# Embedding gather moved to two tile buffers, with the GpSimd prefetch waits and the TensorE tile loop reworked to match

A Trainium2 kernel in raw Bass, reviewed for correctness before it was run.

## The reference

~~~python
import numpy as np
import jax
import jax.numpy as jnp
def _softmax(x, axis=-1):
    return jax.nn.softmax(x, axis=axis)
def _gelu(x):
    return jax.nn.gelu(x, approximate=True)
def _silu(x):
    return jax.nn.silu(x)
def _sigmoid(x):
    return jax.nn.sigmoid(x)
def _layernorm(x, axis=-1, eps=1e-05):
    m = jnp.mean(x, axis=axis, keepdims=True)
    v = jnp.var(x, axis=axis, keepdims=True)
    return (x - m) / jnp.sqrt(v + eps)
def _scatter_add(tgt, idx, src, axis=0):
    return tgt.at[idx].add(src)
def _segment_sum(src, seg, n):
    return jax.ops.segment_sum(src, seg, n)
kernel_name = 'mk_rec_standalone_d1_rec_r8_21c91a'
def setup_inputs(seed: int=0):
    np.random.seed(seed)
    _w = jnp.asarray
    def _rec_inputs():
        import jax
        import jax.numpy as jnp
        _rk = jax.random.key(seed)
        r_dense = -0.00338568 + 1.0005 * jax.random.normal(jax.random.fold_in(_rk, 1), (512, 13), jnp.float32)
        r_sparse_idx = jnp.stack([jax.random.randint(jax.random.fold_in(jax.random.fold_in(_rk, 2), 0), (512,), 2, 12500, jnp.int32), jax.random.randint(jax.random.fold_in(jax.random.fold_in(_rk, 2), 1), (512,), 1, 99999, jnp.int32), jax.random.randint(jax.random.fold_in(jax.random.fold_in(_rk, 2), 2), (512,), 0, 12500, jnp.int32), jax.random.randint(jax.random.fold_in(jax.random.fold_in(_rk, 2), 3), (512,), 5, 12500, jnp.int32), jax.random.randint(jax.random.fold_in(jax.random.fold_in(_rk, 2), 4), (512,), 20, 99993, jnp.int32), jax.random.randint(jax.random.fold_in(jax.random.fold_in(_rk, 2), 5), (512,), 0, 99993, jnp.int32), jax.random.randint(jax.random.fold_in(jax.random.fold_in(_rk, 2), 6), (512,), 2, 99999, jnp.int32), jax.random.randint(jax.random.fold_in(jax.random.fold_in(_rk, 2), 7), (512,), 2, 99995, jnp.int32), jax.random.randint(jax.random.fold_in(jax.random.fold_in(_rk, 2), 8), (512,), 0, 99999, jnp.int32), jax.random.randint(jax.random.fold_in(jax.random.fold_in(_rk, 2), 9), (512,), 2, 99986, jnp.int32), jax.random.randint(jax.random.fold_in(jax.random.fold_in(_rk, 2), 10), (512,), 4, 99999, jnp.int32), jax.random.randint(jax.random.fold_in(jax.random.fold_in(_rk, 2), 11), (512,), 15, 99999, jnp.int32), jax.random.randint(jax.random.fold_in(jax.random.fold_in(_rk, 2), 12), (512,), 0, 99989, jnp.int32), jax.random.randint(jax.random.fold_in(jax.random.fold_in(_rk, 2), 13), (512,), 5, 99990, jnp.int32), jax.random.randint(jax.random.fold_in(jax.random.fold_in(_rk, 2), 14), (512,), 2, 99996, jnp.int32), jax.random.randint(jax.random.fold_in(jax.random.fold_in(_rk, 2), 15), (512,), 3, 99994, jnp.int32), jax.random.randint(jax.random.fold_in(jax.random.fold_in(_rk, 2), 16), (512,), 0, 99998, jnp.int32), jax.random.randint(jax.random.fold_in(jax.random.fold_in(_rk, 2), 17), (512,), 13, 99998, jnp.int32), jax.random.randint(jax.random.fold_in(jax.random.fold_in(_rk, 2), 18), (512,), 10, 12498, jnp.int32), jax.random.randint(jax.random.fold_in(jax.random.fold_in(_rk, 2), 19), (512,), 0, 99999, jnp.int32), jax.random.randint(jax.random.fold_in(jax.random.fold_in(_rk, 2), 20), (512,), 0, 99995, jnp.int32), jax.random.randint(jax.random.fold_in(jax.random.fold_in(_rk, 2), 21), (512,), 1, 99998, jnp.int32), jax.random.randint(jax.random.fold_in(jax.random.fold_in(_rk, 2), 22), (512,), 1, 99997, jnp.int32), jax.random.randint(jax.random.fold_in(jax.random.fold_in(_rk, 2), 23), (512,), 2, 99989, jnp.int32), jax.random.randint(jax.random.fold_in(jax.random.fold_in(_rk, 2), 24), (512,), 6, 12500, jnp.int32), jax.random.randint(jax.random.fold_in(jax.random.fold_in(_rk, 2), 25), (512,), 2, 99995, jnp.int32)], axis=1)
        return (r_dense, r_sparse_idx)
    r_dense, r_sparse_idx = _rec_inputs()
    def _L0_rec_setup():
        import jax, jax.numpy as jnp
        import numpy as np
        B, NF, D, V, NDENSE = (2048, 26, 64, 12500, 13)
        key = jax.random.key(seed)
        ks = jax.random.split(key, 16)
        s = 0.05
        return {'dense': jax.random.normal(ks[0], (B, NDENSE), jnp.float32), 'sparse_idx': jax.random.randint(ks[1], (B, NF), 0, V), 'emb_tables': jax.random.normal(ks[2], (NF, V, D), jnp.float32) * s, 'dw1': jax.random.normal(ks[3], (NDENSE, D), jnp.float32) * s, 'db1': jnp.zeros((D,), jnp.float32), 'dw2': jax.random.normal(ks[4], (D, D), jnp.float32) * s, 'db2': jnp.zeros((D,), jnp.float32), 'ow1': jax.random.normal(ks[5], ((NF + 1) * D + NF * (NF + 1) // 2, 512), jnp.float32) * s, 'ob1': jnp.zeros((512,), jnp.float32), 'ow2': jax.random.normal(ks[6], (512, 256), jnp.float32) * s, 'ob2': jnp.zeros((256,), jnp.float32), 'ow3': jax.random.normal(ks[7], (256, 128), jnp.float32) * s, 'ob3': jnp.zeros((128,), jnp.float32), 'ow4': jax.random.normal(ks[8], (128, 1), jnp.float32) * s, 'ob4': jnp.zeros((1,), jnp.float32)}
    _L0_rec_all = _L0_rec_setup()
    _L0_rec_in = {k: v for k, v in _L0_rec_all.items() if k in ('emb_tables', 'dw1', 'db1', 'dw2', 'db2', 'ow1', 'ob1', 'ow2', 'ob2', 'ow3', 'ob3', 'ow4', 'ob4')}
    del _L0_rec_all
    return {'r_dense': r_dense, 'r_sparse_idx': r_sparse_idx, 'L0_rec_emb_tables': _L0_rec_in['emb_tables'], 'L0_rec_dw1': _L0_rec_in['dw1'], 'L0_rec_db1': _L0_rec_in['db1'], 'L0_rec_dw2': _L0_rec_in['dw2'], 'L0_rec_db2': _L0_rec_in['db2'], 'L0_rec_ow1': _L0_rec_in['ow1'], 'L0_rec_ob1': _L0_rec_in['ob1'], 'L0_rec_ow2': _L0_rec_in['ow2'], 'L0_rec_ob2': _L0_rec_in['ob2'], 'L0_rec_ow3': _L0_rec_in['ow3'], 'L0_rec_ob3': _L0_rec_in['ob3'], 'L0_rec_ow4': _L0_rec_in['ow4'], 'L0_rec_ob4': _L0_rec_in['ob4']}
def reference(r_dense, r_sparse_idx, L0_rec_emb_tables, L0_rec_dw1, L0_rec_db1, L0_rec_dw2, L0_rec_db2, L0_rec_ow1, L0_rec_ob1, L0_rec_ow2, L0_rec_ob2, L0_rec_ow3, L0_rec_ob3, L0_rec_ow4, L0_rec_ob4):
    import jax
    import jax.numpy as jnp
    def _L0_rec_ref(dense, sparse_idx, emb_tables, dw1, db1, dw2, db2, ow1, ob1, ow2, ob2, ow3, ob3, ow4, ob4):
        import jax, jax.numpy as jnp
        import numpy as np
        B, NF, D, V, NDENSE = (2048, 26, 64, 12500, 13)
        h = jax.nn.relu(dense @ dw1 + db1)
        dense_emb = jax.nn.relu(h @ dw2 + db2)
        f_ids = jnp.arange(emb_tables.shape[0])[None, :]
        sparse_emb = emb_tables[f_ids, sparse_idx]
        emb = jnp.concatenate([dense_emb[:, None, :], sparse_emb], axis=1)
        inter = jnp.einsum('bfd,bgd->bfg', emb, emb)
        iu0, iu1 = jnp.triu_indices(emb.shape[1], k=1)
        pairs = inter[:, iu0, iu1]
        z = jnp.concatenate([emb.reshape(emb.shape[0], -1), pairs], axis=1)
        z = jax.nn.relu(z @ ow1 + ob1)
        z = jax.nn.relu(z @ ow2 + ob2)
        z = jax.nn.relu(z @ ow3 + ob3)
        return z @ ow4 + ob4
    y = _L0_rec_ref(r_dense, r_sparse_idx, L0_rec_emb_tables, L0_rec_dw1, L0_rec_db1, L0_rec_dw2, L0_rec_db2, L0_rec_ow1, L0_rec_ob1, L0_rec_ow2, L0_rec_ob2, L0_rec_ow3, L0_rec_ob3, L0_rec_ow4, L0_rec_ob4)
    return y
_drawn_inputs = setup_inputs
def setup_inputs(seed=0):
    import zlib
    import numpy as np
    out = dict(_drawn_inputs(seed))
    spreads = {'L0_rec_db1': (0.0, 0.1),
     'L0_rec_db2': (0.0, 0.1),
     'L0_rec_ob1': (0.0, 0.1),
     'L0_rec_ob2': (0.0, 0.1),
     'L0_rec_ob3': (0.0, 0.1)}
    factors = {}
    for name, (base, spread) in spreads.items():
        noise = np.random.default_rng([zlib.crc32(name.encode()), seed]).standard_normal(out[name].shape)
        drawn = base * np.exp(spread * noise) if base else spread * noise
        out[name] = jnp.asarray(drawn.astype(out[name].dtype))
    for name, factor in factors.items():
        out[name] = (out[name] * factor).astype(out[name].dtype)
    return out
~~~

## The kernel before

This version passed the check below.

~~~python
from contextlib import ExitStack
import concourse.bass as bass
from concourse import mybir
B = 512
NF = 26
V = 12500
D = 64
ND = 13
NE = NF + 1
H1, H2, H3 = 512, 256, 128
P = 128
TILES = B // P
FIELD_CHUNKS = NF // 2
QUAD = 32
SLOTS = 7
QUAD_SLOTS = [6, 6, 7, 7]
PLACES = 4 * SLOTS
DENSE_PLACE = SLOTS - 1
IDLE_PLACE = 2 * SLOTS - 1
SPARSE_PLACES = [SLOTS * q + s for q in range(4) for s in range(QUAD_SLOTS[q])]
ONES_ROW = PLACES
CHUNKS = FIELD_CHUNKS + SLOTS
W_FIRST = 4
W_GROUP = 2
W_GROUPS = CHUNKS // W_GROUP
W_RING = 5
BANK_FROM = [0, 72, P]
AHEAD = 5
LAYER2_AT = {9: (0, 1), 11: (2,)}
LAG = 2
FIRST, LAST = 0, TILES - 1
SPLIT_SLOTS = [(0, 1), (1, 4), (4, SLOTS)]
PARTS = len(SPLIT_SLOTS)
Z1_STEPS = [(0, 1), (1, 2), (2, 4)]
STEPS = len(Z1_STEPS)
LAYER2_STEPS = [[(0, 0)], [(0, 1), (1, 0), (1, 1)], [(0, 2), (0, 3), (1, 2), (1, 3)]]
DENSE_X, DENSE_W1, DENSE_W2, DENSE_B1, DENSE_B2 = 0, B, B + D, B + 2 * D, B + 2 * D + 1
DENSE_COLS = B + 2 * D + 2
IDENT, OW2, OW3 = 0, P, P + 4 * H2
OW4 = OW3 + 2 * H3
OB2, OB3, OB4 = OW4 + 1, OW4 + 3, OW4 + 4
SMALL_COLS = OW4 + 5
F32 = mybir.dt.float32
F32R = mybir.dt.float32r
I32 = mybir.dt.int32
ACT = mybir.ActivationFunctionType
ALU = mybir.AluOpType
def build(nc, idx, tables, dense_pack, small_pack, w1, out):
    with ExitStack() as ctx:
        def sb(name, shape, dt=F32):
            return ctx.enter_context(nc.sbuf_tensor(name, shape, dt))
        def ps(name, shape):
            return ctx.enter_context(nc.psum_tensor(name, shape, F32))
        def sem(name):
            return ctx.enter_context(nc.semaphore(name))
        idx_raw = sb("idx_raw", [P, TILES, NF], I32)
        idx_wrap = sb("idx_wrap", [P, TILES, NF], I32)
        idx_pos = sb("idx_pos", [P, TILES, NF], I32)
        table_base = sb("table_base", [P, TILES, NF], I32)
        rows = sb("rows", [P, TILES, NF], I32)
        gathered = sb("gathered", [P, NF, D])
        dense_sb = sb("dense_sb", [D, DENSE_COLS])
        small = sb("small", [P, SMALL_COLS])
        dense_h = sb("dense_h", [D, B])
        dense_emb = sb("dense_emb", [D, B])
        w_raw = sb("w_raw", [P, W_RING, W_GROUP, H1])
        w_hi = sb("w_hi", [P, CHUNKS, H1], F32R)
        w_lo = sb("w_lo", [P, CHUNKS, H1], F32R)
        emb = sb("emb", [P, P, PLACES])
        x_hi = sb("x_hi", [P, FIELD_CHUNKS, P], F32R)
        x_lo = sb("x_lo", [P, FIELD_CHUNKS, P], F32R)
        pairs = sb("pairs", [P, SLOTS, P])
        p_hi = sb("p_hi", [P, SLOTS, P], F32R)
        p_lo = sb("p_lo", [P, SLOTS, P], F32R)
        z1 = sb("z1", [P, H1])
        z1t = sb("z1t", [P, H1 // P, P])
        z2t = sb("z2t", [P, H2 // P, P])
        z3t = sb("z3t", [P, P])
        y = sb("y", [1, B])
        ident = small[:, IDENT:IDENT + P]
        ow2 = small[:, OW2:OW2 + 4 * H2].rearrange("p (k n) -> p k n", k=4)
        ow3 = small[:, OW3:OW3 + 2 * H3].rearrange("p (k n) -> p k n", k=2)
        ow4 = small[:, OW4:OW4 + 1]
        turned = [ps(f"turned{i}", [P, 512]) for i in range(2)]
        acc = ps("acc", [P, H1])
        inter = [ps(f"inter{i}", [P, 512]) for i in range(2)]
        bank_a, bank_b, bank_c = (ps(f"bank_{x}", [P, 512]) for x in "abc")
        dense_mm1, dense_mm2 = bank_a[0:D, :], bank_b[0:D, :]
        z1_turned = [bank_a[:, 0:P], bank_b[:, 0:P], bank_c[:, 0:2 * P]]
        z2_ps = [bank_a[:, 0:P], bank_b[:, 0:P]]
        z3_ps = inter[0][:, 0:P]
        y_ps = inter[1][0:1, 0:P]
        idx_in = sem("idx_in")
        later_idx_in = sem("later_idx_in")
        base_made = sem("base_made")
        idx_step = sem("idx_step")
        rows_ready = sem("rows_ready")
        rows_done = sem("rows_done")
        dense_in = sem("dense_in")
        small_in = sem("small_in")
        w_in = [sem(f"w_in{i}") for i in range(W_RING)]
        w_hi_done = sem("w_hi_done")
        w_lo_done = sem("w_lo_done")
        dense_mm = sem("dense_mm")
        dense_act = sem("dense_act")
        ones_set = sem("ones_set")
        chunk_in = [sem(f"chunk_in{c}") for c in range(FIELD_CHUNKS)]
        chunk_free = sem("chunk_free")
        x_hi_done = sem("x_hi_done")
        emb_done = sem("emb_done")
        pe_went_on = sem("pe_went_on")
        x_lo_done = sem("x_lo_done")
        dense_placed = sem("dense_placed")
        inter_done = sem("inter_done")
        moved_act = sem("moved_act")
        moved_dve = sem("moved_dve")
        p_hi_done = sem("p_hi_done")
        p_lo_done = sem("p_lo_done")
        acc_done = sem("acc_done")
        z1_done = sem("z1_done")
        z1_turn = sem("z1_turn")
        z1t_done = sem("z1t_done")
        z2_mm = sem("z2_mm")
        z2_act = sem("z2_act")
        z2_dve = sem("z2_dve")
        z3_mm = sem("z3_mm")
        z3_act = sem("z3_act")
        y_mm = sem("y_mm")
        y_done = sem("y_done")
        y_out = sem("y_out")
        block = ctx.enter_context(nc.Block())
        def place(s):
            return SPARSE_PLACES[s]
        def move(copy, k, quads):
            b0, b1 = BANK_FROM[k:k + 2]
            for j in quads:
                for q in range(4):
                    top = QUAD_SLOTS[q]
                    src = inter[k][QUAD * j:QUAD * j + PLACES, 0:(b1 - b0) // 4 * PLACES] \
                        .rearrange("p (n g) -> p n g", g=PLACES)[:, :, SLOTS * q:SLOTS * q + top]
                    dst = pairs[QUAD * q:QUAD * q + PLACES, 0:top, b0:b1] \
                        .rearrange("p s (n j) -> p n s j", j=4)[:, :, :, j]
                    last = copy(dst, src)
            return last
        @block.sync
        def _(sp):
            sp.dma_start(idx_raw[:, 0:1, :], idx[:, 0:1, :]).then_inc(idx_in, 16)
            sp.dma_start(idx_raw[:, 1:TILES, :], idx[:, 1:TILES, :]).then_inc(later_idx_in, 16)
            for g in range(W_GROUPS):
                if g >= W_RING:
                    sp.wait_ge(w_lo_done, g - W_RING + 1)
                sp.dma_start(w_raw[:, g % W_RING], w1[:, g * W_GROUP:(g + 1) * W_GROUP, :]) \
                  .then_inc(w_in[g % W_RING], 16)
            sp.wait_ge(y_done, TILES)
            sp.dma_start(out, y[:]).then_inc(y_out, 16)
            sp.wait_ge(y_out, 16)
        @block.gpsimd
        def _(pool):
            nc.gpsimd.iota(table_base[:], pattern=[[0, TILES], [V, NF]], base=0,
                           channel_multiplier=0).then_inc(base_made, 1)
            for t in range(TILES):
                pool.wait_ge(rows_ready if t == 0 else rows_done, 1)
                if t:
                    pool.wait_ge(chunk_free, (t + 1) * FIELD_CHUNKS)
                    pool.wait_ge(inter_done, 2 * t)
                for s in range(NF):
                    pool.indirect_dma_start(
                        out=gathered[:, s, :], out_offset=None, in_=tables,
                        in_offset=bass.IndirectOffsetOnAxis(ap=rows[:, t, s:s + 1], axis=0),
                    ).then_inc(chunk_in[s // 2], 16)
        @block.tensor
        def _(pe):
            pe.sem_inc(chunk_free, FIELD_CHUNKS)
            pe.wait_ge(dense_in, 16)
            nc.tensor.matmul(dense_mm1, dense_sb[0:ND, DENSE_W1:DENSE_W1 + D],
                             dense_sb[0:ND, DENSE_X:DENSE_X + B], start=True, stop=True).then_inc(dense_mm, 1)
            pe.wait_ge(dense_act, 1)
            nc.tensor.matmul(dense_mm2, dense_sb[:, DENSE_W2:DENSE_W2 + D],
                             dense_h[:], start=True, stop=True).then_inc(dense_mm, 1)
            pe.wait_ge(small_in, 16)
            def product_hi(hi, chunk, first=False):
                nc.tensor.matmul(acc[:], hi, w_hi[:, chunk, :], start=first, stop=False)
                nc.tensor.matmul(acc[:], hi, w_lo[:, chunk, :], start=False, stop=False)
            def product_lo(lo, chunk, last=False):
                return nc.tensor.matmul(acc[:], lo, w_hi[:, chunk, :], start=False, stop=last)
            def turn(t, c):
                pe.wait_ge(chunk_in[c], t * 32 + 32)
                if c >= 2:
                    pe.wait_ge(x_lo_done, t * FIELD_CHUNKS + c - 1)
                nc.tensor.transpose(turned[c % 2][:, 0:P], gathered[:, 2 * c:2 * c + 2, :]
                                    .rearrange("p f d -> p (f d)"), ident).then_inc(chunk_free, 1)
            def field_product(t, c):
                pe.wait_ge(x_lo_done, t * FIELD_CHUNKS + c + 1)
                product_hi(x_hi[:, c, :], c, first=(c == 0))
                product_lo(x_lo[:, c, :], c)
            def interactions(t):
                pe.wait_ge(emb_done, (t + 1) * NF)
                pe.wait_ge(dense_placed, t + 1)
                pe.sem_inc(pe_went_on, 1)
                for k in range(2):
                    for b in range(BANK_FROM[k], BANK_FROM[k + 1]):
                        j, n = b % 4, (b - BANK_FROM[k]) // 4
                        mm = nc.tensor.matmul(inter[k][QUAD * j:QUAD * j + PLACES, n * PLACES:(n + 1) * PLACES],
                                              emb[0:D, b, :], emb[0:D, b, :], start=True, stop=True)
                    mm.then_inc(inter_done, 1)
            def pair_product(t, part):
                pe.wait_ge(p_hi_done, t * PARTS + part + 1)
                for s in range(*SPLIT_SLOTS[part]):
                    product_hi(p_hi[:, s, :], FIELD_CHUNKS + s)
                pe.wait_ge(p_lo_done, t * PARTS + part + 1)
                for s in range(*SPLIT_SLOTS[part]):
                    mm = product_lo(p_lo[:, s, :], FIELD_CHUNKS + s, last=(s == SLOTS - 1))
                if part == PARTS - 1:
                    mm.then_inc(acc_done, 1)
            def z1_to_features(t):
                for step, (k0, k1) in enumerate(Z1_STEPS):
                    pe.wait_ge(z1_done, t * STEPS + step + 1)
                    for k in range(k0, k1):
                        mm = nc.tensor.transpose(z1_turned[step][:, (k - k0) * P:(k - k0 + 1) * P],
                                                 z1[:, k * P:(k + 1) * P], ident)
                    mm.then_inc(z1_turn, 1)
            def layer2(t, steps=range(STEPS)):
                for step in steps:
                    pe.wait_ge(z1t_done, t * STEPS + step + 1)
                    for m, k in LAYER2_STEPS[step]:
                        mm = nc.tensor.matmul(z2_ps[m], ow2[:, k, m * P:(m + 1) * P],
                                              z1t[:, k, :], start=(k == 0), stop=(k == H1 // P - 1))
                        if k == H1 // P - 1:
                            mm.then_inc(z2_mm, 1)
            def layer3(t):
                pe.wait_ge(z2_act, t + 1)
                nc.tensor.matmul(z3_ps, ow3[:, 0, :], z2t[:, 0, :], start=True, stop=False)
                pe.wait_ge(z2_dve, t + 1)
                nc.tensor.matmul(z3_ps, ow3[:, 1, :], z2t[:, 1, :], start=False, stop=True) \
                  .then_inc(z3_mm, 1)
            def layer4(t):
                pe.wait_ge(z3_act, t + 1)
                nc.tensor.matmul(y_ps, ow4, z3t[:], start=True, stop=True).then_inc(y_mm, 1)
            for c in range(AHEAD):
                turn(0, c)
            for c in range(AHEAD):
                pe.wait_ge(w_lo_done, c // W_GROUP + 1)
                field_product(0, c)
            pe.wait_ge(w_lo_done, W_GROUPS)
            def tile(t, first=False, last=False):
                for c in range(AHEAD, FIELD_CHUNKS):
                    turn(t, c)
                    if c - LAG >= AHEAD:
                        field_product(t, c - LAG)
                    if last and c in LAYER2_AT:
                        layer2(t - 1, LAYER2_AT[c])
                held = FIELD_CHUNKS - (2 if last else 1)
                for c in range(FIELD_CHUNKS - LAG, held):
                    field_product(t, c)
                interactions(t)
                for c in range(held, FIELD_CHUNKS):
                    field_product(t, c)
                if not first and not last:
                    layer2(t - 1)
                for part in range(PARTS):
                    if not last:
                        turn(t + 1, part)
                    pair_product(t, part)
                if not last:
                    turn(t + 1, PARTS)
                if not first:
                    layer3(t - 1)
                z1_to_features(t)
                if not last:
                    field_product(t + 1, 0)
                    for c in range(PARTS + 1, AHEAD):
                        turn(t + 1, c)
                    field_product(t + 1, 1)
                if not first:
                    layer4(t - 1)
                if not last:
                    for c in range(2, AHEAD):
                        field_product(t + 1, c)
            tile(FIRST, first=True)
            with pe.Fori(FIRST + 1, LAST) as t:
                tile(t)
            tile(LAST, last=True)
            layer2(LAST)
            layer3(LAST)
            layer4(LAST)
        @block.scalar
        def _(act):
            act.dma_start(dense_sb[:], dense_pack).then_inc(dense_in, 16)
            act.dma_start(small[:], small_pack).then_inc(small_in, 16)
            act.wait_ge(dense_in, 16)
            act.wait_ge(dense_mm, 1)
            nc.scalar.activation(dense_h[:], dense_mm1, ACT.Relu,
                                 bias=dense_sb[:, DENSE_B1:DENSE_B1 + 1]).then_inc(dense_act, 1)
            act.wait_ge(dense_mm, 2)
            nc.scalar.activation(dense_emb[:], dense_mm2, ACT.Relu,
                                 bias=dense_sb[:, DENSE_B2:DENSE_B2 + 1]).then_inc(dense_act, 1)
            def weights_hi(g):
                act.wait_ge(w_in[g % W_RING], 16 * (g // W_RING + 1))
                nc.scalar.activation(w_hi[:, g * W_GROUP:(g + 1) * W_GROUP, :], w_raw[:, g % W_RING],
                                     ACT.Copy).then_inc(w_hi_done, 1)
            for g in range(W_FIRST):
                weights_hi(g)
            act.wait_ge(small_in, 16)
            def keep(t, c):
                bank = turned[c % 2]
                act.wait_ge(chunk_free, t * FIELD_CHUNKS + FIELD_CHUNKS + c + 1)
                nc.scalar.activation(emb[:, :, place(2 * c)], bank[:, 0:P], ACT.Copy).then_inc(emb_done, 1)
                nc.scalar.activation(emb[0:D, :, place(2 * c + 1)], bank[D:P, 0:P], ACT.Copy) \
                  .then_inc(emb_done, 1)
                nc.scalar.activation(x_hi[:, c, :], bank[:, 0:P], ACT.Copy).then_inc(x_hi_done, 1)
            def dense_place(t):
                tile = bass.ds(t * P, P)
                nc.scalar.activation(emb[0:D, :, DENSE_PLACE], dense_emb[:, tile], ACT.Copy)
                nc.scalar.activation(pairs[0:D, SLOTS - 1, :], dense_emb[:, tile], ACT.Copy).then_inc(dense_placed, 1)
            def moves(t):
                for k in range(2):
                    act.wait_ge(inter_done, t * 2 + k + 1)
                    move(lambda dst, src: nc.scalar.activation(dst, src, ACT.Copy), k, (0, 1)) \
                        .then_inc(moved_act, 1)
                act.wait_ge(moved_act, t * 2 + 2)
                act.wait_ge(moved_dve, t * 2 + 2)
            def pairs_hi(part):
                slots = slice(*SPLIT_SLOTS[part])
                nc.scalar.activation(p_hi[:, slots, :], pairs[:, slots, :], ACT.Copy).then_inc(p_hi_done, 1)
            def z1_relu(t):
                act.wait_ge(acc_done, t + 1)
                for k0, k1 in Z1_STEPS:
                    nc.scalar.activation(z1[:, k0 * P:k1 * P], acc[:, k0 * P:k1 * P], ACT.Relu).then_inc(z1_done, 1)
            def z2_relu(t):
                act.wait_ge(z2_mm, t * 2 + 1)
                nc.scalar.activation(z2t[:, 0, :], z2_ps[0], ACT.Relu,
                                     bias=small[:, OB2:OB2 + 1]).then_inc(z2_act, 1)
            def z3_relu(t):
                act.wait_ge(z3_mm, t + 1)
                nc.scalar.activation(z3t[:], z3_ps, ACT.Relu,
                                     bias=small[:, OB3:OB3 + 1]).then_inc(z3_act, 1)
            def tile(t, first=False, last=False):
                for c in range(AHEAD, FIELD_CHUNKS):
                    keep(t, c)
                    if last and c == FIELD_CHUNKS - 1:
                        z2_relu(t - 1)
                moves(t)
                for part in range(PARTS):
                    pairs_hi(part)
                if not first and not last:
                    z2_relu(t - 1)
                if not last:
                    for c in range(PARTS):
                        keep(t + 1, c)
                z1_relu(t)
                if not first:
                    z3_relu(t - 1)
                if not last:
                    for c in range(PARTS, AHEAD):
                        keep(t + 1, c)
                    act.wait_ge(p_lo_done, (t + 1) * PARTS)
                    dense_place(t + 1)
            act.wait_ge(ones_set, 2)
            act.wait_ge(dense_act, 2)
            dense_place(FIRST)
            for c in range(AHEAD):
                keep(0, c)
            for g in range(W_FIRST, W_GROUPS):
                weights_hi(g)
            tile(FIRST, first=True)
            with act.Fori(FIRST + 1, LAST) as t:
                tile(t)
            tile(LAST, last=True)
            z2_relu(LAST)
            z3_relu(LAST)
        @block.vector
        def _(dve):
            dve.wait_ge(idx_in, 16)
            def row_numbers(n, tiles, to, done):
                nc.vector.tensor_scalar(idx_wrap[:, tiles, :], idx_raw[:, tiles, :], 0, V, ALU.is_lt, ALU.mult) \
                  .then_inc(idx_step, 1)
                dve.wait_ge(idx_step, n + 1)
                nc.vector.scalar_tensor_tensor(idx_pos[:, tiles, :], idx_raw[:, tiles, :], -V,
                                               idx_wrap[:, tiles, :], ALU.max, ALU.add).then_inc(idx_step, 1)
                dve.wait_ge(idx_step, n + 2)
                dve.wait_ge(base_made, 1)
                nc.vector.scalar_tensor_tensor(to, idx_pos[:, tiles, :], V - 1, table_base[:, tiles, :],
                                               ALU.min, ALU.add).then_inc(done, 1)
            row_numbers(0, slice(0, 1), rows[:, 0:1, :], rows_ready)
            dve.wait_ge(later_idx_in, 16)
            row_numbers(2, slice(1, TILES), rows[:, 1:TILES, :], rows_done)
            nc.vector.memset(pairs[:], 1.0).then_inc(ones_set, 1)
            nc.vector.memset(emb[:, :, IDLE_PLACE], 0.0).then_inc(ones_set, 1)
            def weights_lo(g):
                dve.wait_ge(w_hi_done, g + 1)
                chunks = slice(g * W_GROUP, (g + 1) * W_GROUP)
                nc.vector.tensor_tensor(w_lo[:, chunks, :], w_raw[:, g % W_RING], w_hi[:, chunks, :],
                                        ALU.subtract).then_inc(w_lo_done, 1)
            for g in range(W_FIRST):
                weights_lo(g)
            dve.wait_ge(small_in, 16)
            def split(t, c):
                dve.wait_ge(x_hi_done, t * FIELD_CHUNKS + c + 1)
                nc.vector.tensor_tensor(x_lo[:, c, :], turned[c % 2][:, 0:P], x_hi[:, c, :], ALU.subtract) \
                  .then_inc(x_lo_done, 1)
            def moves(t):
                for k in range(2):
                    dve.wait_ge(inter_done, t * 2 + k + 1)
                    move(nc.vector.tensor_copy, k, (2, 3)).then_inc(moved_dve, 1)
            def pairs_lo(t, part):
                dve.wait_ge(p_hi_done, t * PARTS + part + 1)
                slots = slice(*SPLIT_SLOTS[part])
                nc.vector.tensor_tensor(p_lo[:, slots, :], pairs[:, slots, :], p_hi[:, slots, :],
                                        ALU.subtract).then_inc(p_lo_done, 1)
            def z1_features(t):
                for step, (k0, k1) in enumerate(Z1_STEPS):
                    dve.wait_ge(z1_turn, t * STEPS + step + 1)
                    nc.vector.tensor_copy(z1t[:, k0:k1, :], z1_turned[step].rearrange("p (k b) -> p k b", b=P)) \
                      .then_inc(z1t_done, 1)
            def z2_relu(t):
                dve.wait_ge(z2_mm, t * 2 + 2)
                nc.vector.tensor_scalar(z2t[:, 1, :], z2_ps[1], small[:, OB2 + 1:OB2 + 2], 0.0,
                                        ALU.add, ALU.max).then_inc(z2_dve, 1)
            def outputs(t):
                dve.wait_ge(y_mm, t + 1)
                nc.vector.tensor_scalar(y[:, bass.ds(t * P, P)], y_ps, small[0:1, OB4:OB4 + 1], None,
                                        ALU.add).then_inc(y_done, 1)
            def tile(t, first=False, last=False):
                for c in range(AHEAD, FIELD_CHUNKS):
                    split(t, c)
                    if last and c == FIELD_CHUNKS - 1:
                        z2_relu(t - 1)
                moves(t)
                for part in range(PARTS):
                    pairs_lo(t, part)
                if not first and not last:
                    z2_relu(t - 1)
                if not last:
                    for c in range(PARTS):
                        split(t + 1, c)
                z1_features(t)
                if not last:
                    split(t + 1, PARTS)
                if not first:
                    outputs(t - 1)
                if not last:
                    for c in range(PARTS + 1, AHEAD):
                        split(t + 1, c)
            for c in range(AHEAD):
                split(0, c)
            for g in range(W_FIRST, W_GROUPS):
                weights_lo(g)
            tile(FIRST, first=True)
            with dve.Fori(FIRST + 1, LAST) as t:
                tile(t)
            tile(LAST, last=True)
            z2_relu(LAST)
            outputs(LAST)
def lay_out(inputs):
    import numpy as np
    def given(name):
        return np.asarray(inputs[name])
    ow1 = given("L0_rec_ow1")
    w1 = np.zeros((P, CHUNKS, H1), ow1.dtype)
    fields = ow1[D:NE * D].reshape(FIELD_CHUNKS, P, H1)
    w1[:, 0:FIELD_CHUNKS] = fields.transpose(1, 0, 2)
    places = [DENSE_PLACE, *SPARSE_PLACES]
    for g in range(1, NE):
        q, slot = divmod(places[g], SLOTS)
        for f in range(g):
            pair = NE * D + f * NE - f * (f + 1) // 2 + g - f - 1
            w1[QUAD * q + places[f], FIELD_CHUNKS + slot] = ow1[pair]
    w1[0:D, CHUNKS - 1] = ow1[0:D]
    w1[ONES_ROW, FIELD_CHUNKS] = given("L0_rec_ob1")
    dense_pack = np.zeros((D, DENSE_COLS), ow1.dtype)
    dense_pack[0:ND, DENSE_X:DENSE_X + B] = given("r_dense").T
    dense_pack[0:ND, DENSE_W1:DENSE_W1 + D] = given("L0_rec_dw1")
    dense_pack[:, DENSE_W2:DENSE_W2 + D] = given("L0_rec_dw2")
    dense_pack[:, DENSE_B1] = given("L0_rec_db1")
    dense_pack[:, DENSE_B2] = given("L0_rec_db2")
    small = np.zeros((P, SMALL_COLS), ow1.dtype)
    small[:, IDENT:IDENT + P] = np.eye(P, dtype=ow1.dtype)
    small[:, OW2:OW2 + 4 * H2] = given("L0_rec_ow2").reshape(4, P, H2).transpose(1, 0, 2).reshape(P, -1)
    small[:, OW3:OW3 + 2 * H3] = given("L0_rec_ow3").reshape(2, P, H3).transpose(1, 0, 2).reshape(P, -1)
    small[:, OW4:OW4 + 1] = given("L0_rec_ow4")
    small[:, OB2:OB2 + 2] = given("L0_rec_ob2").reshape(2, P).T
    small[:, OB3] = given("L0_rec_ob3")
    small[0, OB4] = given("L0_rec_ob4")[0]
    idx = given("r_sparse_idx").reshape(TILES, P, NF).transpose(1, 0, 2)
    return {
        "idx": np.ascontiguousarray(idx),
        "tables": given("L0_rec_emb_tables").reshape(NF * V, D),
        "dense_pack": dense_pack,
        "small_pack": small,
        "w1": w1,
    }
def kernel(**inputs):
    import concourse.bacc as bacc
    from concourse.bass_utils import run_bass_kernel_spmd
    nc = bacc.Bacc("TRN2", target_bir_lowering=False, num_devices=1)
    arrays = lay_out(inputs)
    args = [nc.dram_tensor(name, a.shape, mybir.dt.from_np(a.dtype), kind="ExternalInput").ap()
            for name, a in arrays.items()]
    out = nc.dram_tensor("out", (1, B), F32, kind="ExternalOutput").ap()
    build(nc, *args, out)
    got = run_bass_kernel_spmd(nc, [arrays], core_ids=[0])
    return got.results[0]["out"].reshape(B, 1)
~~~

## The change

The gather of embedding rows gets a second buffer, so that GpSimd can fetch tile t+1 while TensorE is still transposing tile t. GpSimd no longer waits for the previous tile's transposes and interactions. It waits only until tile t-2 has left the half it is about to overwrite, in two steps: eight chunks at slot 0 and all thirteen at slot 16. TensorE's middle tiles are unrolled in Python so that `t % 2` is a constant in the transpose's operand.

~~~diff
--- before.py
+++ after.py
@@ -24,8 +24,9 @@
 W_GROUP = 2
 W_GROUPS = CHUNKS // W_GROUP
 W_RING = 5
 BANK_FROM = [0, 72, P]
+FREE_AT = {0: 8, 16: FIELD_CHUNKS}
 AHEAD = 5
 LAYER2_AT = {9: (0, 1), 11: (2,)}
 LAG = 2
 FIRST, LAST = 0, TILES - 1
@@ -57,9 +58,9 @@
         idx_wrap = sb("idx_wrap", [P, TILES, NF], I32)
         idx_pos = sb("idx_pos", [P, TILES, NF], I32)
         table_base = sb("table_base", [P, TILES, NF], I32)
         rows = sb("rows", [P, TILES, NF], I32)
-        gathered = sb("gathered", [P, NF, D])
+        gathered = sb("gathered", [P, 2, NF, D])
         dense_sb = sb("dense_sb", [D, DENSE_COLS])
         small = sb("small", [P, SMALL_COLS])
         dense_h = sb("dense_h", [D, B])
         dense_emb = sb("dense_emb", [D, B])
@@ -159,14 +160,13 @@
             nc.gpsimd.iota(table_base[:], pattern=[[0, TILES], [V, NF]], base=0,
                            channel_multiplier=0).then_inc(base_made, 1)
             for t in range(TILES):
                 pool.wait_ge(rows_ready if t == 0 else rows_done, 1)
-                if t:
-                    pool.wait_ge(chunk_free, (t + 1) * FIELD_CHUNKS)
-                    pool.wait_ge(inter_done, 2 * t)
                 for s in range(NF):
+                    if t >= 2 and s in FREE_AT:
+                        pool.wait_ge(chunk_free, t * FIELD_CHUNKS + FREE_AT[s] - FIELD_CHUNKS)
                     pool.indirect_dma_start(
-                        out=gathered[:, s, :], out_offset=None, in_=tables,
+                        out=gathered[:, t % 2, s, :], out_offset=None, in_=tables,
                         in_offset=bass.IndirectOffsetOnAxis(ap=rows[:, t, s:s + 1], axis=0),
                     ).then_inc(chunk_in[s // 2], 16)
         @block.tensor
         def _(pe):
@@ -186,9 +186,9 @@
             def turn(t, c):
                 pe.wait_ge(chunk_in[c], t * 32 + 32)
                 if c >= 2:
                     pe.wait_ge(x_lo_done, t * FIELD_CHUNKS + c - 1)
-                nc.tensor.transpose(turned[c % 2][:, 0:P], gathered[:, 2 * c:2 * c + 2, :]
+                nc.tensor.transpose(turned[c % 2][:, 0:P], gathered[:, t % 2, 2 * c:2 * c + 2, :]
                                     .rearrange("p f d -> p (f d)"), ident).then_inc(chunk_free, 1)
             def field_product(t, c):
                 pe.wait_ge(x_lo_done, t * FIELD_CHUNKS + c + 1)
                 product_hi(x_hi[:, c, :], c, first=(c == 0))
@@ -276,9 +276,9 @@
                 if not last:
                     for c in range(2, AHEAD):
                         field_product(t + 1, c)
             tile(FIRST, first=True)
-            with pe.Fori(FIRST + 1, LAST) as t:
+            for t in range(FIRST + 1, LAST):
                 tile(t)
             tile(LAST, last=True)
             layer2(LAST)
             layer3(LAST)
~~~

## The check

The check is the build for the chip, then a run in the instruction-level simulator with its race detector on. The run must end, and the outputs must be finite and agree with the reference within bounds. The ways it can end:

A. it passes
B. a data race: two accesses to the same memory (SBUF, PSUM or DRAM) that nothing orders, a PSUM bank conflict among them
C. a semaphore race: a wait that different increments can meet, or an increment or clear that is not ordered with a wait and can change what the wait sees
D. deadlock or hang: instructions wait on each other for ever, whether the build finds the cycle, the simulator stops, or the run times out
E. NaN or inf turns up in an output or on the way
F. wrong values: finite, but they differ from the reference by more than the check allows
G. a read of memory that was never written or still holds another tile's data, or an access out of bounds
H. the build refuses the kernel: no space, an operand or instruction that the hardware rules do not allow, or a check of the builder such as low-precision accumulation
I. the chip stops the program with an error

## The review, before the run

**Reuse of `gathered`.** GpSimd's DMAs write it and `turn` reads it. `chunk_free` starts at 13 from `pe.sem_inc(chunk_free, FIELD_CHUNKS)` and gains one per transpose, so it reaches 13 + 13t + c + 1 after turn(t, c).
- Tile 2 at slot 0 waits for 2·13 + 8 − 13 = 21, which is turn(0, 7). Slots 0 to 15 are chunks 0 to 7, so this covers them.
- Tile 2 at slot 16 waits for 26, which is turn(0, 12).
- Tile 3 waits for 34 and 39, which are turn(1, 7) and turn(1, 12).

All increments come from TensorE in program order. The write-after-read side is right, provided that each transpose is itself ordered after its own gather.

**`chunk_in[c]`, the least trusted place.** There are still 13 semaphores, one per chunk, shared by both halves of the buffer. Each tile adds 2 × 16 through `.then_inc(chunk_in[s // 2], 16)`. TensorE waits with `pe.wait_ge(chunk_in[c], t * 32 + 32)`.

In the old version tile t's gathers waited for `chunk_free` ≥ 13(t+1). Every transpose of tile t-1, and so every wait on `chunk_in` for that tile, had passed before another increment could be issued. Exactly 32 new counts were possible at each wait, so the wait needed both DMAs.

Now tile 1 waits only for `rows_done`, and `if t >= 2` skips it. Up to four DMAs can be in flight on one `chunk_in[c]`: (0, 2c), (0, 2c+1), (1, 2c) and (1, 2c+1), for 64 counts in all. The wait for 32 can be met by 16 from (0, 2c) plus 16 from (1, 2c), or by partial counts of all four. It no longer proves that (0, 2c+1) has landed.

Tiles 2 and 3 have the same fault. Tile 2's slot 0 is held only for turn(0, 7), while tile 1's gathers may be outstanding and TensorE's wait for 64 has not passed.

Sharing the GpSimd queue does not repair this. The Trainium skill's "DMA: Bandwidth & Descriptors" says that a DMA's 16 increments come from engines that finish independently. It also says that two in-flight DMAs on one semaphore can satisfy an earlier wait early, and it asks for one semaphore per in-flight slot. The rest of the kernel keeps that rule: `w_in` has one semaphore per ring slot, and slot reuse is held by `w_lo_done`. The gather needed 2 × 13 semaphores, with tile t on set `t % 2`, or a wait for tile t-1's arrival.

This does not depend on timing. No path orders TensorE's wait for 32 before tile 1's increments, so a detector that tracks ordering should report it even if simulated DMAs finish in issue order. With in-order completion the values would be correct. A detector that treats one queue as FIFO would let it pass. The same hole could instead be reported as a transpose racing with a gather write.

**Deadlock.** Closed. Tile 2 needs turns of tile 0 only, and tile 3 needs turns of tile 1 only. Those turns need gathers issued earlier in GpSimd's order.

**Dropped `inter_done` wait.** Safe for data. The interactions read `emb`, and only `turn` reads `gathered`.

**TensorE unrolling.** Same calls for t = 1 and 2, with the same counts. ScalarE and VectorE keep their own `Fori`, and their waits are unchanged.

**PSUM.** `turned[c % 2]` is still protected by the `x_lo_done` wait. The other banks and their ordering are untouched.

**Space.** `gathered` grows from 6,656 to 13,312 bytes per partition. The total is about 176 KB against roughly 208 KiB usable.

**Shapes.** `gathered[:, t % 2, 2 * c:2 * c + 2, :]` is 128 contiguous floats per partition, and the gather's output is [128, 64] as before.

**Row numbers.** `rows` is ready for tiles 1 to 3 through `rows_done`.

**Numerics.** Unchanged.

Chances: A 22%, B 12%, C 60%, D 1%, E 1%, F 1%, G 2%, H 1%, I 0%.

Forecast: C

## The result

The version failed with a semaphore race.

~~~text
SemaphoreRace: Pool (I-157) increments semaphore 118:chunk_in0 from 32 to 48 and is not ordered after PE (I-404)'s wait for it >= 32, which can be met by Pool (I-78) (incremented it to 16), Pool (I-81) (incremented it to 32) and also by Pool (I-81) (incremented it to 32) and this update: on hardware the wait may pass after either.
~~~

## The repair

A later version passed the same check. Against the failing version:

~~~diff
--- before.py
+++ after.py
@@ -105,7 +105,7 @@
         dense_mm = sem("dense_mm")
         dense_act = sem("dense_act")
         ones_set = sem("ones_set")
-        chunk_in = [sem(f"chunk_in{c}") for c in range(FIELD_CHUNKS)]
+        chunk_in = [[sem(f"chunk_in{h}_{c}") for c in range(FIELD_CHUNKS)] for h in range(2)]
         chunk_free = sem("chunk_free")
         x_hi_done = sem("x_hi_done")
         emb_done = sem("emb_done")
@@ -167,7 +167,7 @@
                     pool.indirect_dma_start(
                         out=gathered[:, t % 2, s, :], out_offset=None, in_=tables,
                         in_offset=bass.IndirectOffsetOnAxis(ap=rows[:, t, s:s + 1], axis=0),
-                    ).then_inc(chunk_in[s // 2], 16)
+                    ).then_inc(chunk_in[t % 2][s // 2], 16)
         @block.tensor
         def _(pe):
             pe.sem_inc(chunk_free, FIELD_CHUNKS)
@@ -184,7 +184,7 @@
             def product_lo(lo, chunk, last=False):
                 return nc.tensor.matmul(acc[:], lo, w_hi[:, chunk, :], start=False, stop=last)
             def turn(t, c):
-                pe.wait_ge(chunk_in[c], t * 32 + 32)
+                pe.wait_ge(chunk_in[t % 2][c], t // 2 * 32 + 32)
                 if c >= 2:
                     pe.wait_ge(x_lo_done, t * FIELD_CHUNKS + c - 1)
                 nc.tensor.transpose(turned[c % 2][:, 0:P], gathered[:, t % 2, 2 * c:2 * c + 2, :]
~~~

## Why

**The lines.** The fault comes from GpSimd's waits, which were changed, and two statements whose semaphore use was not. The change replaced the old per-tile waits with `if t >= 2 and s in FREE_AT:`, so tile 1's gathers wait only for `rows_done`. The increment `.then_inc(chunk_in[s // 2], 16)` and the wait `pe.wait_ge(chunk_in[c], t * 32 + 32)` still used one semaphore per chunk for both halves of `gathered`.

**Why the old version was sound.** Before every tile t after the first, GpSimd waited for `chunk_free` ≥ (t + 1) · 13. For tile 1 that is 26. The count is 13 from `pe.sem_inc(chunk_free, FIELD_CHUNKS)` plus tile 0's thirteen transposes, so every `chunk_in` wait of tile 0 had already passed. When TensorE waited for 32, the only increments that could exist were the two 16s of that tile.

**The message, counted out.** Only s = 0 and s = 1 increment `chunk_in[0]`, so each tile gives it two increments in GpSimd's order.
- I-78 (to 16) and I-81 (to 32) are tile 0's two gathers.
- I-157 (32 to 48) is the third increment, which is tile 1, s = 0.
- The wait for at least 32 on this semaphore is turn(0, 0), since `t * 32 + 32` is 32 only at t = 0.

Nothing between tile 0's and tile 1's gathers makes GpSimd wait for turn(0, 0). I-81 and I-157 can therefore make up the 32 without I-78. TensorE could then transpose a chunk with up to half its rows not yet landed.

The same arithmetic applies to the other chunks. It also applies to tile 2, whose slots wait for no transpose later than tile 0's and so can meet tile 1's wait for 64. The run stopped at the first report and shows neither.

**The repair.** Its three edits are one unit and each is needed.
- The declaration makes a 2 × 13 set of semaphores.
- The increment becomes `chunk_in[t % 2][s // 2]`, so tile 1 no longer touches tile 0's semaphore.
- The wait becomes `t // 2 * 32 + 32`, because each semaphore now gets increments from every second tile. Tiles 0 and 1 wait for 32, and tiles 2 and 3 for 64.

What remains is reuse within one half, tile 2 after tile 0 and tile 3 after tile 1. The unchanged `FREE_AT` waits order it.
- Tile 2's slots 0 to 15 (chunks 0 to 7) follow `chunk_free` ≥ 21, which is turn(0, 7).
- Its slots 16 to 25 follow 26, which is turn(0, 12).
- Tile 3 has 34 and 39, which are turn(1, 7) and turn(1, 12).

Each of those transposes comes after its own `chunk_in` wait in TensorE's order. Every new increment therefore follows the earlier wait on the same semaphore. This cures the fault: each wait again needs exactly the two DMAs whose data it guards.

**Not part of the cause.** The second buffer's size and the unrolled TensorE loop stay in the passing version. The `inter_done` wait stays out too, but dropping it did remove an ordering: it had held tile t's gathers until tile t-1's interactions, which follow that tile's transposes in TensorE's order, so keeping it would also have ordered these increments. The unrolling in fact makes `t % 2` and `t // 2` plain Python integers in `turn`.

**Not settled.** The runs do not show whether a data race on `gathered` would also have been reported, or whether the simulated values were wrong.

## On a chip

Yes, it could do harm. The Trainium skill's "DMA: Bandwidth & Descriptors" says that a DMA's 16 counts come from engines that finish independently, and that sharing one semaphore between DMAs in flight has let a wait pass early and stale data be read on trn2. Here `turn` could transpose rows that had not arrived and give wrong values with no error; this kernel was not run on a chip.

## The review in hindsight

The review was right. The deciding step was the comparison of what could be in flight at each wait: the old `chunk_free` wait allowed exactly 32 new counts, while the new code lets four DMAs and 64 counts reach one `chunk_in[c]`. From this it named tile 1's increments against TensorE's wait for 32, which is the pair in the message, and it proposed the 2 × 13 semaphores that the repair uses.

It left 22% on a pass and noted that "A detector that treats one queue as FIFO would let it pass". The tool's message settles that point: it pairs I-81 with the later update although I-78 came first on the same engine.

## What to carry to other kernels

When a buffer is doubled so that a producer can run ahead, recount every arrival semaphore as well as the buffer's reuse wait. Ask which increments may be in flight when each wait is tested, and whether any subset other than the intended one reaches the number. Give each buffer half its own DMA semaphores, rescale the wait to that half's own trips, and check that the reuse wait also orders the next increment after the last wait on the same semaphore.
